# A change to a kernel

A Trainium2 kernel in raw Bass. Each change is traced through the code before it is run; then its result is given, and at the end why.

## The inputs

The reference program's inputs, by name, type and shape:

~~~text
L0_attn_X: float32 [4, 1024, 128]
L0_attn_Wq: float32 [128, 1024]
L0_attn_Wk: float32 [128, 1024]
L0_attn_Wv: float32 [128, 1024]
L0_attn_Wpost: float32 [1024, 128]
L0_ffn_router_w: float32 [8, 128]
L0_ffn_w1: float32 [8, 128, 256]
L0_ffn_w2: float32 [8, 256, 128]
L0_c: float32 [4, 128]
L0_wmod: float32 [128, 768]
L1_attn_Wq: float32 [128, 128]
L1_attn_Wk: float32 [128, 128]
L1_attn_Wv: float32 [128, 128]
L1_attn_Wo: float32 [128, 128]
L1_ffn_gate_w: float32 [8, 128]
L1_ffn_w1: float32 [8, 128, 128]
L1_ffn_b1: float32 [8, 128]
L1_ffn_w2: float32 [8, 128, 128]
L1_ffn_b2: float32 [8, 128]
L1_ffn_w3: float32 [8, 128, 128]
L1_ffn_b3: float32 [8, 128]
L1_ffn_sw1: float32 [256, 128]
L1_ffn_sw2: float32 [256, 128]
L1_ffn_sw3: float32 [128, 256]
L1_c: float32 [4, 128]
L1_wmod: float32 [128, 768]
L2_attn_wq: float32 [128, 32]
L2_attn_bq: float32 [32]
L2_attn_wqc: float32 [32, 0]
L2_attn_bqc: float32 [0]
L2_attn_wqr: float32 [128, 128]
L2_attn_bqr: float32 [128]
L2_attn_wkv: float32 [128, 32]
L2_attn_bkv: float32 [32]
L2_attn_wkr: float32 [128, 128]
L2_attn_bkr: float32 [128]
L2_attn_wkc: float32 [32, 0]
L2_attn_bkc: float32 [0]
L2_attn_wv: float32 [32, 128]
L2_attn_bv: float32 [128]
L2_attn_wo: float32 [128, 128]
L2_attn_bo: float32 [128]
L2_ffn_ln_gamma: float32 [128]
L2_ffn_ln_beta: float32 [128]
L2_ffn_abel_w: float32 [128, 128]
L2_ffn_abel_b: float32 [128]
L2_ffn_moe_gate_w: float32 [128, 8]
L2_ffn_moe_gate_b: float32 [8]
L2_ffn_ew1: float32 [8, 128, 256]
L2_ffn_eb1: float32 [8, 256]
L2_ffn_ew2: float32 [8, 256, 128]
L2_ffn_eb2: float32 [8, 128]
L2_ffn_gens: float32 [3, 128, 128]
L2_ffn_gc_w: float32 [256, 1]
L2_ffn_gc_b: float32 [1]
L2_c: float32 [4, 128]
L2_wmod: float32 [128, 768]
L3_attn_Wq_w: float32 [128, 128]
L3_attn_Wq_b: float32 [128]
L3_attn_Wk_w: float32 [128, 128]
L3_attn_Wk_b: float32 [128]
L3_attn_Wv_w: float32 [128, 128]
L3_attn_Wv_b: float32 [128]
L3_attn_Wo_w: float32 [128, 128]
L3_attn_Wo_b: float32 [128]
L3_attn_Ww_w: float32 [16, 128]
L3_attn_Ww_b: float32 [16]
L3_attn_Wr_w: float32 [16, 128]
L3_attn_Wr_b: float32 [16]
L3_ffn_gate_w: float32 [8, 128]
L3_ffn_gate_b: float32 [8]
L3_ffn_w1: float32 [8, 512, 128]
L3_ffn_b1: float32 [8, 512]
L3_ffn_w2: float32 [8, 128, 512]
L3_ffn_b2: float32 [8, 128]
L3_c: float32 [4, 128]
L3_wmod: float32 [128, 768]
~~~

## The kernel

This version passes the check below. Parts that the changes do not touch are left out, as marked.

~~~python
from contextlib import ExitStack
import concourse.bass as bass
from concourse import mybir
F32 = mybir.dt.float32
F32R = mybir.dt.float32r
BF16 = mybir.dt.bfloat16
I32 = mybir.dt.int32
U32 = mybir.dt.uint32
ALU = mybir.AluOpType
ACT = mybir.ActivationFunctionType
AX = mybir.AxisListType.X
P = 128
BATCH = 4
SEQ = 1024
TILES = SEQ // P
NT = BATCH * TILES
TOK = BATCH * SEQ
LAYERS = 4
CH = 512
NCH = TOK // CH
EXPERTS = 8
EPS = 1e-5
SHIFT_A, SCALE_A, GATE_A, SHIFT_B, SCALE_B, GATE_B = range(6)
class Memory:
    pass
def bcast(ap, n):
    return ap.unsqueeze(2).broadcast_to((*ap.shape, n))
# ... lines 28 to 31 left out
    s_v = sem("mod_vector_steps")
# ... lines 33 to 54 left out
            def _(act):
                act.wait_ge(s_c, 16 * (1 + LAYERS))
                act.activation(cs[:], cT[:], ACT.Silu).then_inc(s_silu, 1)
            @block.tensor
            def _(pe):
                pe.wait_ge(s_c, 16 * (1 + LAYERS))
                pe.wait_ge(s_silu, 1)
                for l in range(LAYERS):
                    for j in range(6):
                        mm = pe.matmul(mod_ps[:, (l * 6 + j) * BATCH:(l * 6 + j + 1) * BATCH],
                                       wmod[:, l, j * P:(j + 1) * P], cs[:, l * BATCH:(l + 1) * BATCH],
                                       start=True, stop=True)
                mm.then_inc(s_mm, 1)
# ... lines 68 to 80 left out
def norm_transpose(nc, t, sem, name, layer, shift, scale, load=None):
    add = not t.first
    t.first = False
    s_yt = sem(f"{name}_res_transposed")
    s_add = sem(f"{name}_res_added")
    s_st, s_mv = sem(f"{name}_ln_statistics"), sem(f"{name}_ln_mean_variance")
    s_var, s_v = sem(f"{name}_ln_variance"), sem(f"{name}_ln_vector_steps")
    s_sd = sem(f"{name}_ln_deviation")
    s_xn = sem(f"{name}_ln_normalised")
    s_tr = sem(f"{name}_ln_transposed")
    s_ht = sem(f"{name}_ln_modulated")
    half = TILES // 2
    STEPS = 6
    with ExitStack() as ctx:
# ... lines 95 to 99 left out
        with nc.Block() as block:
            if load is not None:
                @block.sync
                def _(sp):
                    load(sp)
            @block.vector
            def _(dve):
                def statistics(b):
# ... lines 108 to 114 left out
                    for i in range(b * TILES, (b + 1) * TILES):
                        dve.bn_stats(st[:, i, :], t.X[:, i, :]).then_inc(s_st, 1)
                def mean_variance(b):
                    dve.wait_ge(s_st, (b + 1) * TILES)
                    for i in range(b * TILES, (b + 1) * TILES):
                        dve.bn_aggr(mv[:, i, :], st[:, i, :]).then_inc(s_mv, 1)
                    dve.wait_ge(s_mv, (b + 1) * TILES)
                    tl = slice(b * TILES, (b + 1) * TILES)
                    dve.tensor_scalar(sc[:, VAR, tl], mv[:, tl, 1], EPS, None, ALU.add).then_inc(s_var, 1)
                def normalise(b):
                    tl = slice(b * TILES, (b + 1) * TILES)
                    v = b * STEPS
                    def done(instruction):
                        nonlocal v
                        v += 1
                        instruction.then_inc(s_v, 1)
                        dve.wait_ge(s_v, v)
# ... lines 132 to 148 left out
            def _(act):
                def modulate(b):
                    for c in (2 * b, 2 * b + 1):
                        act.wait_ge(s_tr, c + 1)
                        act.activation(t.HT[:, c * CH:(c + 1) * CH], t.PS[:, 4 + c % 4, :], ACT.Identity,
                                       bias=t.MOD[:, layer, shift, b:b + 1],
                                       scale=t.MOD[:, layer, scale, b:b + 1]).then_inc(s_ht, 1)
# ... lines 156 to 164 left out
            def _(pe):
                def turn_back(b):
                    for c in (2 * b, 2 * b + 1):
                        if c >= 4:
                            pe.wait_ge(s_add, c - 3)
                        for i in range(half):
                            mm = pe.transpose(t.PS[:, c % 4, i * P:(i + 1) * P],
                                              t.YT[:, (c * half + i) * P:(c * half + i + 1) * P], t.ident[:])
                        mm.then_inc(s_yt, 1)
                def turn(b):
                    for c in (2 * b, 2 * b + 1):
                        pe.wait_ge(s_xn, (c + 1) * half)
                        if c >= 4:
                            pe.wait_ge(s_ht, c - 3)
                        for i in range(half):
                            mm = pe.transpose(t.PS[:, 4 + c % 4, i * P:(i + 1) * P], xn[:, c * half + i, :], t.ident[:])
                        mm.then_inc(s_tr, 1)
                if add:
                    turn_back(0)
                for b in range(BATCH):
                    if add and b + 1 < BATCH:
                        turn_back(b + 1)
# ... lines 187 to 220 stand in the diff
    s_lg = sem(f"{name}_logits")
    s_v = sem(f"{name}_route_vector_steps")
    s_e = sem(f"{name}_route_exponentials")
    s_tr = sem(f"{name}_route_transposed")
    s_gt = sem(f"{name}_route_copied")
    s_parts = sem(f"{name}_route_parts_ready")
    shape = [P, NT, EXPERTS]
    with ExitStack() as ctx:
        def sb(n, s, dt=F32):
            return ctx.enter_context(nc.sbuf_tensor(f"{name}_{n}", s, dt))
        lg, rest = sb("lg", shape), sb("rest", shape)
        top, first, second = sb("top", shape), sb("first", shape), sb("second", shape)
        where, wheref = sb("where", shape, U32), sb("wheref", [P, NT, 2])
        w = sb("w", shape)
        ratio, total, share = sb("ratio", [P, NT]), sb("total", [P, NT]), sb("share", [P, NT])
        g = sb("g", [P, NT, 4, EXPERTS], BF16)
        logits_ps = t.PS[:, 0, 0:NT * EXPERTS].rearrange("p (i e) -> p i e", e=EXPERTS)
        gt_ps = [t.PS[:, 1 + b, :].bitcast(BF16) for b in range(BATCH)]
        with nc.Block() as block:
            @block.tensor
            def _(pe):
                for i in range(NT):
                    mm = pe.matmul(logits_ps[:, i, :], src[:, i * P:(i + 1) * P], router, start=True, stop=True)
                mm.then_inc(s_lg, 1)
                pe.wait_ge(s_parts, 1)
                for b in range(BATCH):
# ... lines 247 to 249 left out
                    mm.then_inc(s_tr, 1)
            @block.scalar
            def _(act):
                if kind == SOFTMAX_TOP2:
                    act.wait_ge(s_v, 3)
                    act.activation(lg[:], lg[:], ACT.Exp).then_inc(s_e, 1)
# ... lines 256 to 258 left out
                for b in range(BATCH):
                    act.wait_ge(s_tr, b + 1)
                    act.activation(t.GT[0:GATE_ROWS, b * SEQ:(b + 1) * SEQ], gt_ps[b][0:GATE_ROWS, 0:SEQ],
                                   ACT.Copy).then_inc(s_gt, 1)
            @block.vector
            def _(dve):
                v = 0
                def done(instruction):
                    nonlocal v
                    v += 1
                    instruction.then_inc(s_v, 1)
                    dve.wait_ge(s_v, v)
                dve.wait_ge(s_lg, 1)
# ... lines 272 to 282 left out
                last = None
                for i in range(NT):
                    last = dve.max(top[:, i], lg[:, i])
# ... lines 286 to 290 left out
                for i in range(NT):
                    last = dve.max_index(where[:, i], top[:, i], lg[:, i])
                done(last)
                done(dve.tensor_copy(wheref[:], where[:, :, 0:2]))
                places = t.iota8[:].unsqueeze(1).broadcast_to(shape)
# ... lines 296 to 318 left out
def experts(nc, t, sem, name, src, acc, hid, w1_d, w2_d, b1_d, b2_d, act_fn, gate_at):
# ... lines 320 to 324 left out
    s_up = sem(f"{name}_first_products")
    s_relu = sem(f"{name}_relu")
    s_h = sem(f"{name}_hidden_ready")
    s_y = sem(f"{name}_second_products")
    s_gp = sem(f"{name}_gate_rows")
# ... lines 330 to 332 left out
    with ExitStack() as ctx:
        def sb(n, s, dt=F32):
            return ctx.enter_context(nc.sbuf_tensor(f"{name}_{n}", s, dt))
        w1 = [sb(f"w1_{k}", [P, hid]) for k in range(2)]
        w2 = [sb(f"w2_{k}", [P, hid // P, P]) for k in range(2)]
# ... lines 338 to 341 left out
        gate = sb("gate", [P, 2, CH])
        gated = sb("gated", [P, 2, CH])
        up_ps = [t.PS[:, 2 * k:2 * k + 2, :] for k in range(2)]
        g_ps = [t.PS[:, 4 + k, :] for k in range(2)]
        y_ps = [t.PS[:, 6 + k, :] for k in range(2)]
        with nc.Block() as block:
            @block.sync
            def _(sp):
                def load(e, k):
                    sp.dma_start(w1[k][:], w1_d[bass.ds(e, 1)].rearrange("a p f -> p (a f)")).then_inc(s_w[k], 16)
                    sp.dma_start(w2[k][:], w2_d[bass.ds(e, 1)].rearrange("a (j p) f -> p (a j) f", p=P)).then_inc(s_w[k], 16)
                    if b1_d is not None:
                        sp.dma_start(b1[k][:], b1_d[bass.ds(e, 1)].rearrange("a p j -> p (a j)")).then_inc(s_w[k], 16)
                        sp.dma_start(b2[k][:], b2_d[bass.ds(e, 1)].rearrange("a p o -> p (a o)")).then_inc(s_w[k], 16)
# ... lines 356 to 364 left out
            def _(pe):
# ... lines 366 to 380 left out
                def down(i, u, part):
# ... lines 382 to 390 left out
                with pe.Fori(0, EXPERTS // 2) as i:
                    steps = [(u, part) for u in range(units) for part in range(parts)]
# ... lines 393 to 400 left out
            def _(act):
                act.sem_inc(s_g, 2)
                with act.Fori(0, EXPERTS // 2) as i:
                    for u in range(units):
                        k = u // NCH
                        for part in range(parts):
# ... lines 407 to 411 left out
                            else:
                                act.wait_ge(s_y, i * units * parts + n + 1)
                                for j in range(2):
                                    m = 2 * part + j
                                    a = act.activation(h[:, n % 2, j, :], up_ps[n % 2][:, j, :], act_fn,
                                                       bias=b1[k][:, m:m + 1])
# ... lines 418 to 423 left out
            def _(dve):
# ... lines 425 to 433 left out
                def weigh(i, u):
# ... lines 435 to 437 left out
                    if b2_d is None:
                        dve.tensor_tensor(gated[:, u % 2], y_ps[u % 2], gate[:, u % 2], ALU.mult).then_inc(s_t, 1)
                    else:
                        dve.scalar_tensor_tensor(gated[:, u % 2], y_ps[u % 2], b2[u // NCH][:, 0:1],
                                                 gate[:, u % 2], ALU.add, ALU.mult).then_inc(s_t, 1)
# ... lines 443 to 460 left out
def gate_in_place(nc, t, sem, name, layer, gate):
    s = sem(f"{name}_gate_applied")
    with nc.Block() as block:
        @block.vector
        def _(dve):
            for b in range(BATCH):
                y = t.YT[:, b * SEQ:(b + 1) * SEQ]
                dve.tensor_scalar(y, y, t.MOD[:, layer, gate, b:b + 1], None, ALU.mult).then_inc(s, 1)
            dve.wait_ge(s, BATCH)
def open_gates(nc, t, sem, name, d, ctx, router, bias=None, norm=None):
# ... lines 471 to 475 left out
    s_c, s_k = sem(f"{name}_gates_cleared"), sem(f"{name}_gate_constants_ready")
    with nc.sbuf_tensor(f"{name}_sel_f32", [P, 2 * EXPERTS, P], F32) as sel:
        def load(sp):
            sp.dma_start(router_sb[:], router).then_inc(s, 16)
            sp.dma_start(sel[:], d["gate_rows"]).then_inc(s, 16)
            sp.dma_start(t.iota8[:], d["iota8"]).then_inc(s, 16)
            if bias is not None:
                sp.dma_start(bias_sb[:], bias.broadcast_to((P, EXPERTS))).then_inc(s, 16)
        if norm is not None:
            norm(load)
        with nc.Block() as block:
            if norm is None:
                @block.sync
                def _(sp):
                    load(sp)
            @block.gpsimd
            def _(pool):
                pool.memset(t.GT[:], 0.0).then_inc(s_c, 1)
                pool.wait_ge(s_c, 1)
            @block.vector
            def _(dve):
                dve.wait_ge(s, 48 if bias is None else 64)
                dve.tensor_copy(t.ident_bf[:], t.ident[:]).then_inc(s_k, 1)
                dve.tensor_copy(t.Sel[:], sel[:]).then_inc(s_k, 1)
                dve.wait_ge(s_k, 2)
    return router_sb[:], None if bias is None else bias_sb[:]
def ffn0(nc, t, sem, d):
    with ExitStack() as ctx:
        router, _ = open_gates(nc, t, sem, "f0", d, ctx, d["L0_router"],
                               norm=lambda load: norm_transpose(nc, t, sem, "f0", 0, SHIFT_B, SCALE_B, load))
# ... lines 506 to 519 stand in the diff
    s_gp = sem(f"{name}_gate_rows")
    s_g = sem(f"{name}_gates_ready")
    s_xs = sem(f"{name}_scaled_inputs")
    s_up = sem(f"{name}_first_products")
    s_h = sem(f"{name}_hidden_ready")
    s_x3 = sem(f"{name}_third_ready")
    s_y = sem(f"{name}_second_products")
    s_t = sem(f"{name}_products_taken")
    s_a = sem(f"{name}_added")
    with ExitStack() as ctx:
        def sb(n, s, dt=F32):
            return ctx.enter_context(nc.sbuf_tensor(f"{name}_{n}", s, dt))
        w = [sb(f"w_{k}", [P, 3, P]) for k in range(2)]
        bias = [sb(f"b_{k}", [P, 3]) for k in range(2)]
        gate = sb("gate", [P, 2, 2, CH])
        xs, h, x3, prod = sb("xs", [P, 2, CH]), sb("h", [P, 2, CH]), sb("x3", [P, 2, CH]), sb("prod", [P, 2, CH])
        up_ps = [t.PS[:, 2 * k:2 * k + 2, :] for k in range(2)]
        g_ps = t.PS[:, 4:6, :]
        y_ps = [t.PS[:, 6 + k, :] for k in range(2)]
        with nc.Block() as block:
            @block.sync
            def _(sp):
                def load(e, k):
                    sp.dma_start(w[k][:], w_d[bass.ds(e, 1)].rearrange("a p j f -> p (a j) f")).then_inc(s_w[k], 16)
                    sp.dma_start(bias[k][:], b_d[bass.ds(e, 1)].rearrange("a p j -> p (a j)")).then_inc(s_w[k], 16)
                for k in range(2):
                    load(k, k)
                with sp.Fori(0, EXPERTS // 2 - 1) as i:
                    for k in range(2):
                        sp.wait_ge(s_y, (2 * i + k + 1) * NCH + 2)
# ... lines 550 to 552 left out
            def _(pe):
                def spread(i, u, k, c):
# ... lines 555 to 559 left out
                    mm.then_inc(s_gp, 1)
                def up(i, u):
# ... lines 562 to 569 left out
                    mm.then_inc(s_up, 1)
                def down(i, u):
                    pe.wait_ge(s_h, i * units + u + 3)
                    pe.wait_ge(s_t, i * units + u + 1)
                    pe.matmul(y_ps[u % 2], w[u // NCH][:, 2, :], h[:, u % 2, :], start=True, stop=True).then_inc(s_y, 1)
# ... lines 575 to 584 left out
            def _(act):
                act.sem_inc(s_g, 1)
                act.sem_inc(s_h, 2)
                with act.Fori(0, EXPERTS // 2) as i:
# ... lines 589 to 593 left out
                    for u in range(units):
# ... lines 595 to 598 left out
                        act.activation(h[:, u % 2], up_ps[u % 2][:, 0, :], ACT.Silu,
                                       bias=bias[u // NCH][:, 0:1]).then_inc(s_h, 1)
# ... lines 601 to 642 left out
def shared_expert(nc, t, sem, name, src, acc, d):
    s_w = sem(f"{name}_shared_weights_loaded")
    s_u1, s_u2 = sem(f"{name}_shared_up1"), sem(f"{name}_shared_up2")
    s_si, s_m = sem(f"{name}_shared_silu"), sem(f"{name}_shared_product")
    s_y, s_a = sem(f"{name}_shared_down"), sem(f"{name}_shared_added")
    with ExitStack() as ctx:
        def sb(n, s, dt=F32):
            return ctx.enter_context(nc.sbuf_tensor(f"{name}_{n}", s, dt))
# ... lines 651 to 657 left out
            def _(sp):
                sp.dma_start(w[:], d["L1_shared"]).then_inc(s_w, 16)
            @block.tensor
            def _(pe):
                def down(c):
                    pe.wait_ge(s_m, c + 1)
                    if c >= 2:
                        pe.wait_ge(s_a, c - 1)
                    for j in range(2):
                        mm = pe.matmul(y[c % 2], w[:, 4 + j, :], m[:, c % 2, j, :], start=(j == 0), stop=(j == 1))
                    mm.then_inc(s_y, 1)
# ... lines 669 to 683 left out
            def _(act):
                for c in range(NCH):
                    act.wait_ge(s_u1, c + 1)
                    if c >= 2:
                        act.wait_ge(s_m, c - 1)
                    act.activation(silu[:, c % 2], u1[c % 2], ACT.Silu).then_inc(s_si, 1)
# ... lines 690 to 706 left out
        router, _ = open_gates(nc, t, sem, "f1", d, ctx, d["L1_router"],
                               norm=lambda load: norm_transpose(nc, t, sem, "f1", 1, SHIFT_B, SCALE_B, load))
# ... lines 709 to 712 left out
ROTATIONS = 3
SQUARINGS = 16
TAYLOR = [1.0, 1.0, 1 / 2, 1 / 6, 1 / 24, 1 / 120, 1 / 720, 1 / 5040, 1 / 40320, 1 / 362880]
THETA = 0.5
def matrix_exponentials(nc, t, sem, d):
    s_in, s_v, s_mm = sem("expm_loaded"), sem("expm_vector_steps"), sem("expm_products")
    s_sq = sem("expm_squarings")
    FIRST = 22
    shape = [P, 2 * ROTATIONS, P]
    with ExitStack() as ctx:
        def sb(n, s, dt=F32):
            return ctx.enter_context(nc.sbuf_tensor(f"expm_{n}", s, dt))
# ... lines 725 to 727 left out
        ones = sb("ones", [P, P])
        norm, thr, flag = sb("norm", [P, ROTATIONS]), sb("thr", [P, 1]), sb("flag", [P, ROTATIONS])
        inv = sb("inv", [P, ROTATIONS])
        table = sb("table", [P, 2, SQUARINGS + 1])
# ... lines 732 to 735 left out
            def _(sp):
                sp.dma_start(b1[:], d["L2_gens"]).then_inc(s_in, 16)
                sp.dma_start(table[:], d["expm_table"]).then_inc(s_in, 16)
# ... lines 739 to 768 left out
                def done(instruction):
                    nonlocal v
                    v += 1
                    instruction.then_inc(s_v, 1)
                    dve.wait_ge(s_v, v)
# ... lines 774 to 820 left out
def norm_features(nc, t, sem, xn, d):
    s_in, s_one = sem("n2_loaded"), sem("n2_ones_ready")
    s_mean, s_c, s_sq = sem("n2_means"), sem("n2_centred"), sem("n2_squares")
    s_var, s_v, s_sd, s_xn = sem("n2_variances"), sem("n2_vector_steps"), sem("n2_deviation"), sem("n2_normalised")
    with ExitStack() as ctx:
        def sb(n, s, dt=F32):
            return ctx.enter_context(nc.sbuf_tensor(f"n2_{n}", s, dt))
        affine, ones = sb("affine", [P, 2]), sb("ones", [P, P])
# ... lines 829 to 833 left out
            def _(sp):
                sp.dma_start(affine[:], d["L2_norm"]).then_inc(s_in, 16)
# ... lines 836 to 867 left out
                def done(instruction):
                    nonlocal v
                    v += 1
                    instruction.then_inc(s_v, 1)
                    dve.wait_ge(s_v, v)
# ... lines 873 to 896 left out
def mix(nc, t, sem, xn, d):
    s_in, s_w = sem("m2_loaded"), sem("m2_mix_weights_ready")
    s_p, s_a, s_m = sem("m2_products"), sem("m2_abel_ready"), sem("m2_moe_ready")
    s_z, s_g, s_v = sem("m2_mix_logits"), sem("m2_mix_gates"), sem("m2_vector_steps")
    with ExitStack() as ctx:
        def sb(n, s, dt=F32):
            return ctx.enter_context(nc.sbuf_tensor(f"m2_{n}", s, dt))
# ... lines 904 to 908 left out
            def _(sp):
                sp.dma_start(wa[:], d["L2_abel_w"]).then_inc(s_in, 16)
                sp.dma_start(ba[:], d["L2_abel_b"]).then_inc(s_in, 16)
                sp.dma_start(mw[:], d["L2_mix_w"]).then_inc(s_in, 16)
                sp.dma_start(mb[:], d["L2_mix_b"].broadcast_to((P, 1))).then_inc(s_in, 16)
# ... lines 914 to 982 left out
        router, bias = open_gates(nc, t, sem, "f2", d, ctx, d["L2_router"], d["L2_router_b"])
# ... lines 984 to 987 left out
HEADS = 16
HD = P // HEADS
def attention3(nc, t, sem, d):
    Q, K, V, W, R = 0, P, 2 * P, 3 * P, 3 * P + HEADS
    COLS = 3 * P + 2 * HEADS
    s_in, s_p, s_qkv = sem("a3_loaded"), sem("a3_projected"), sem("a3_biased")
    s_v, s_act, s_s = sem("a3_vector_steps"), sem("a3_scalar_steps"), sem("a3_scores")
    s_sv, s_o = sem("a3_weighted_values"), sem("a3_heads_out")
    s_tr, s_ot, s_y, s_yt = sem("a3_transposed"), sem("a3_transposes_copied"), sem("a3_output"), sem("a3_gated")
    with ExitStack() as ctx:
        def sb(n, s, dt=F32):
            return ctx.enter_context(nc.sbuf_tensor(f"a3_{n}", s, dt))
        w, bias = sb("w", [P, COLS]), sb("bias", [P, COLS])
# ... lines 1001 to 1008 left out
        def load(sp):
            sp.dma_start(w[:], d["L3_qkvwr"]).then_inc(s_in, 16)
            sp.dma_start(bias[:], d["L3_qkvwr_b"].broadcast_to((P, COLS))).then_inc(s_in, 16)
            sp.dma_start(wo[:], d["L3_wo"]).then_inc(s_in, 16)
            sp.dma_start(bo[:], d["L3_bo"]).then_inc(s_in, 16)
# ... lines 1014 to 1042 left out
            def _(act):
                act.wait_ge(s_v, 1)
                act.activation(nrm[:], n2[:], ACT.Sqrt).then_inc(s_act, 1)
                act.activation(qkv[:, :, W:COLS], qkv[:, :, W:COLS], ACT.Sigmoid).then_inc(s_act, 1)
                for c in range(NCH):
                    act.wait_ge(s_tr, c + 1)
                    act.activation(ot[:, c * CH:(c + 1) * CH], t.PS[:, 4 + c % 2, :], ACT.Copy).then_inc(s_ot, 1)
# ... lines 1050 to 1052 left out
                def done(instruction):
                    nonlocal v
                    v += 1
                    instruction.then_inc(s_v, 1)
                    dve.wait_ge(s_v, v)
# ... lines 1058 to 1121 left out
            def _(pool):
                FIRST, EACH = 9, 3
                for s in range(BATCH):
                    pool.wait_ge(s_s, s + 3)
                    pool.wait_ge(s_v, FIRST + 2 + EACH * s)
                    pool.tensor_tensor(sv[:].rearrange("p s (h e) -> p (s h) e", e=HD),
                                       qkv[:, :, V:W].rearrange("p i (h e) -> p i h e", e=HD),
                                       bcast(score[:], HD), ALU.mult).then_inc(s_sv, 1)
def causal_attention(nc, t, sem, name, layer, w_d, rows, rope_d, bias_d, down_d, scale):
# ... lines 1131 to 1133 left out
    LAG, RING, STACKS = 2, 4, 3
# ... lines 1135 to 1212 left out
    s_in, s_cst, s_ones = sem(f"{name}_loaded"), sem(f"{name}_constants"), sem(f"{name}_ones_set")
# ... lines 1214 to 1224 left out
    s_rx, s_rc = sem(f"{name}_rotary_products"), sem(f"{name}_sums_inverted")
    with ExitStack() as ctx:
        def sb(n, s, dt=F32):
            return ctx.enter_context(nc.sbuf_tensor(f"{name}_{n}", s, dt))
        split = nc.dram_tensor(f"{name}_split", [2, 2, 2 * GROUPS, 2, 2 * HD, SEQ], F32, kind="Internal").ap()
        w, rope = sb("w", [P, 6, P]), sb("rope", [P, 2, SEQ])
        bias, wd, bd = sb("bias", [P, 6]), sb("wd", [P, 32]), sb("bd", [32, 1])
# ... lines 1232 to 1246 left out
        def load(sp):
            sp.dma_start(w[:], w_d).then_inc(s_in, 16)
            sp.dma_start(rope[:], rope_d).then_inc(s_in, 16)
            sp.dma_start(mask[:], rows["causal"]).then_inc(s_in, 16)
            if biased:
                sp.dma_start(bias[:], bias_d[0]).then_inc(s_in, 16)
                sp.dma_start(wd[:], down_d).then_inc(s_in, 16)
                sp.dma_start(bd[:], bias_d[1]).then_inc(s_in, 16)
        LOADED = 16 * (6 if biased else 3)
# ... lines 1256 to 1588 left out
def attention0(nc, t, sem, d):
    WIDE = 64
    PAIRS = HEADS // 2
    NS, NB = 8, 16
# ... lines 1593 to 1603 left out
    s_rc = sem("a0_sums_inverted")
# ... lines 1605 to 1608 left out
    s_ge, s_y, s_yt, s_z = sem("a0_gelu"), sem("a0_output"), sem("a0_gated"), sem("a0_input_added")
    with ExitStack() as ctx:
        def sb(n, s, dt=F32):
            return ctx.enter_context(nc.sbuf_tensor(f"a0_{n}", s, dt))
        wqk, wv, wo = sb("wqk", [P, 2, 2, P]), sb("wv", [P, P]), sb("wo", [P, PAIRS, P])
        ones = sb("ones", [P, WIDE])
# ... lines 1615 to 1626 left out
        first, second = [], []
# ... lines 1628 to 1635 left out
        def load(sp):
            sp.dma_start(wqk[:], d["L0_qk"][0]).then_inc(s_wq, 16)
            sp.dma_start(wv[:], d["L0_v"][0]).then_inc(s_wv, 16)
            sp.dma_start(wo[:], d["L0_post"]).then_inc(s_wo, 16)
        norm_transpose(nc, t, sem, "a0", 0, SHIFT_A, SCALE_A, load)
        with nc.Block() as block:
# ... lines 1642 to 1756 left out
            def _(act):
# ... lines 1758 to 1762 left out
                def exponentiate(J, c, n):
                    j, i = n // 4, n % 4
                    act.wait_ge(s_mx, J * 2 * NS + NS * c + n + 1)
                    act.activation(probs[c][:, j, i, :], score_ps[n % 2], ACT.Exp,
                                   bias=nmax[:, NS * c + n:NS * c + n + 1],
# ... lines 1768 to 1806 left out
            def _(dve):
                def split_low(J, k):
                    h, r = k // 2, k % 2
                    dve.wait_ge(s_hi, J * 4 + k + 1)
                    if r == 0:
                        rows = qs[WIDE:, h, :]
# ... lines 1813 to 1821 left out
                def invert_sums(it, c):
# ... lines 1823 to 1825 left out
                    dve.reciprocal(rec[:, c], sums[:, c]).then_inc(s_rc, 1)
# ... lines 1827 to 1837 left out
                dve.sem_inc(s_rc, 1)
# ... lines 1839 to 1843 left out
                with dve.Fori(0, BATCH) as b:
# ... lines 1845 to 1868 left out
                    dve.wait_ge(s_y, b + 1)
                    for c in range(2):
                        y = t.YT[:, bass.ds(b * SEQ + c * CH, CH)]
                        dve.tensor_tensor(y, t.PS[:, 6 + c, :], t.HT[:, bass.ds(b * SEQ + c * CH, CH)],
                                          ALU.add).then_inc(s_z, 1)
                    for c in range(2):
                        dve.wait_ge(s_z, b * 2 + c + 1)
                        y = t.YT[:, bass.ds(b * SEQ + c * CH, CH)]
                        dve.tensor_scalar(y, y, t.MOD[:, 0, GATE_A, bass.ds(b, 1)], None, ALU.mult).then_inc(s_yt, 1)
def program(nc, d, out):
    with ExitStack() as ctx:
        def sb(name, shape, dt=F32):
            return ctx.enter_context(nc.sbuf_tensor(name, shape, dt))
        in_use = []
        def sem(name):
            in_use.append(nc.alloc_semaphore(name))
            return in_use[-1]
        def clear_semaphores():
            nc.clear_and_free_semaphores(in_use)
            nc.all_engine_barrier()
            in_use.clear()
        t = Memory()
        t.first = True
        t.X, t.HT, t.YT = sb("X", [P, NT, P]), sb("HT", [P, TOK]), sb("YT", [P, TOK])
        t.MOD, t.iota8 = sb("MOD", [P, LAYERS, 6, BATCH]), sb("iota8", [P, EXPERTS])
# ... lines 1894 to 1904 stand in the diff
        return np.asarray(inputs[name])
    def c(x):
        return np.ascontiguousarray(x)
    out = {"L0_attn_X": c(a("L0_attn_X")),
           "c_T": c(np.concatenate([a(f"L{l}_c") for l in range(LAYERS)]).T)}
    for l in range(LAYERS):
        out[f"L{l}_wmod"] = c(a(f"L{l}_wmod"))
    out["ident"] = np.eye(P, dtype=np.float32)
    out["iota8"] = np.tile(np.arange(EXPERTS, dtype=np.float32), (P, 1))
    sel = np.zeros((P, 2 * EXPERTS, P), np.float32)
    for e in range(EXPERTS):
        for k in range(3):
            sel[k * EXPERTS + e, e] = 1.0
        sel[3 * EXPERTS + e, EXPERTS + e] = 1.0
    out["gate_rows"] = sel
    def heads(name):
        return a(name).reshape(P, 8, 2, 64).transpose(1, 0, 2, 3)
    wrap = np.arange(9) % 8
    qk = np.stack([heads("L0_attn_Wq"), heads("L0_attn_Wk")], 3)
    out["L0_qk"] = c(np.concatenate([qk, qk], 4)[wrap])
    out["L0_v"] = c(a("L0_attn_Wv").reshape(P, 8, P).transpose(1, 0, 2)[wrap])
# ... lines 1926 to 1937 left out
    table = np.stack([THETA * 2.0 ** np.arange(SQUARINGS + 1), 2.0 ** -np.arange(SQUARINGS + 1)])
# ... lines 1939 to 1953 left out
    order = f.reshape(HEADS // 4, 2, 2, HD).transpose(0, 2, 3, 1).reshape(-1)
# ... lines 1955 to 1960 left out
    out["L1_attn_w"] = c(np.stack([q[:, order], q[:, order ^ 1], k[:, order], k[:, order ^ 1],
                              a("L1_attn_Wv").T, a("L1_attn_Wo").T], 1))
    two = np.float32(1.0) / np.float32(10000.0) ** (np.arange(0, P, 2, dtype=np.float32) / np.float32(P))
    out["L2_rope"] = rope(two[f % (P // 2)], f < P // 2)[order]
    swap = (f + P // 2) % P
    q, k = a("L2_attn_wqr"), a("L2_attn_wkr")
    v = np.zeros((P, P), np.float32)
    v[0:32], v[32] = a("L2_attn_wv"), a("L2_attn_bv")
    out["L2_attn_w"] = c(np.stack([q[:, order], q[:, swap[order]], k[:, order], k[:, swap[order]], v, a("L2_attn_wo")], 1))
    qb, kb = a("L2_attn_bqr"), a("L2_attn_bkr")
    out["L2_attn_b"] = c(np.stack([qb[order], qb[swap[order]], kb[order], kb[swap[order]], a("L2_attn_bv"), a("L2_attn_bo")], 1))
    out["L2_down"] = c(a("L2_attn_wkv"))
    out["L2_latent_b"] = c(a("L2_attn_bkv"))[:, None]
    names = ("Wq", "Wk", "Wv", "Ww", "Wr")
    out["L3_qkvwr"] = c(np.concatenate([a(f"L3_attn_{n}_w").T for n in names], 1))
    out["L3_qkvwr_b"] = c(np.concatenate([a(f"L3_attn_{n}_b") for n in names]))[None]
    out["L3_wo"] = c(a("L3_attn_Wo_w").T)
    out["L3_bo"] = c(a("L3_attn_Wo_b"))[:, None]
    out["L3_router"] = c(a("L3_ffn_gate_w").T)
    out["L3_router_b"] = c(a("L3_ffn_gate_b"))[None]
    out["L3_w1"] = c(a("L3_ffn_w1").transpose(0, 2, 1))
# ... lines 1982 to 1987 stand in the diff
    import concourse.bacc as _bacc
    from concourse.bass_utils import run_bass_kernel_spmd as _run
    arrays = {f"in_{k}": v for k, v in layout(inputs).items()}
    nc = _bacc.Bacc("TRN2", target_bir_lowering=False, num_devices=1)
    d = {k[3:]: nc.dram_tensor(k, v.shape, mybir.dt.from_np(v.dtype), kind="ExternalInput").ap()
         for k, v in arrays.items()}
    out = nc.dram_tensor("out", (BATCH, SEQ, P), F32, kind="ExternalOutput").ap()
    program(nc, d, out)
    r = _run(nc, [arrays], core_ids=[0])
    return _np.asarray(r.results[0]["out"])
~~~

## The check

Each version is built for the chip and then run in the instruction-level simulator with its race detector on. The run must end, and the outputs must be finite and agree with the reference within bounds. A version can fail by a data race, a semaphore race, a deadlock, NaN or inf, wrong values, a read of memory that it has not written, or a refusal by the build. The simulator fills memory that was never written with NaN and refuses most reads of bytes that still belong to an earlier tile.

## Change 1, to the kernel above

~~~diff
--- before.py
+++ after.py
@@ -187,34 +187,6 @@
                     if b:
                         turn(b - 1)
                 turn(BATCH - 1)
-def last_residual(nc, t, sem, out):
-    s_tr, s_add, s_out = sem("last_transposed"), sem("last_added"), sem("last_stored")
-    half = TILES // 2
-    with nc.Block() as block:
-        @block.tensor
-        def _(pe):
-            for c in range(NCH):
-                if c >= 4:
-                    pe.wait_ge(s_add, c - 3)
-                for i in range(half):
-                    mm = pe.transpose(t.PS[:, c % 4, i * P:(i + 1) * P],
-                                      t.YT[:, (c * half + i) * P:(c * half + i + 1) * P], t.ident[:])
-                mm.then_inc(s_tr, 1)
-        @block.vector
-        def _(dve):
-            for c in range(NCH):
-                dve.wait_ge(s_tr, c + 1)
-                x = t.X[:, c * half:(c + 1) * half, :]
-                dve.tensor_tensor(x, t.PS[:, c % 4, :].rearrange("p (i f) -> p i f", f=P), x,
-                                  ALU.add).then_inc(s_add, 1)
-        @block.sync
-        def _(sp):
-            for c in range(NCH):
-                b, h = c // 2, c % 2 * (SEQ // 2)
-                sp.wait_ge(s_add, c + 1)
-                sp.dma_start(out[b, h:h + SEQ // 2].rearrange("(i p) f -> p i f", p=P),
-                             t.X[:, c * half:(c + 1) * half, :]).then_inc(s_out, 16)
-            sp.wait_ge(s_out, 16 * NCH)
 GATE_ROWS = 4 * EXPERTS
 TOP2_SOFTMAX, SOFTMAX_TOP2, TOP1 = range(3)
 def route(nc, t, sem, name, src, router, bias, kind):
@@ -506,14 +478,307 @@
         route(nc, t, sem, "f0", t.HT, router, None, TOP2_SOFTMAX)
         experts(nc, t, sem, "f0", t.HT, t.YT, 2 * P, d["L0_w1"], d["L0_w2"], None, None, None, 0)
         gate_in_place(nc, t, sem, "f0", 0, GATE_B)
-def ffn3(nc, t, sem, d):
+def ffn3(nc, t, sem, d, out):
+    HID, SLOT, NAME = 4, 256, "f3"
+    USED = (TOK + EXPERTS * (SLOT - 1)) // SLOT
+    HALVES, RING = SLOT // P, 4
+    W1, W2 = HID * P + HID, HID * P + P
+    s_in, s_wt = sem("f3_constants_loaded"), sem("f3_weights_loaded")
+    s_k = sem("f3_constants_converted")
+    s_lg, s_v = sem("f3_logits"), sem("f3_route_vector_steps")
+    s_rt, s_rc = sem("f3_rows_transposed"), sem("f3_rows_copied")
+    s_m, s_ct, s_pf = sem("f3_choices"), sem("f3_counted"), sem("f3_ranked")
+    s_tx, s_sl = sem("f3_experts_of_tiles"), sem("f3_slots_found")
+    s_gx, s_gp, s_gb = sem("f3_gates_widened"), sem("f3_gate_rows_made"), sem("f3_gate_rows_copied")
+    s_sc = sem("f3_rows_scattered")
+    s_xl = [sem(f"f3_slots_loaded_{k}") for k in range(RING)]
+    s_tr, s_xt = sem("f3_slots_transposed"), sem("f3_slots_copied")
+    s_w1, s_w2 = sem("f3_first_weights_picked"), sem("f3_second_weights_picked")
+    s_up, s_dn = sem("f3_first_products"), sem("f3_second_products")
+    s_ha, s_hd = sem("f3_hidden_by_scalar"), sem("f3_hidden_by_vector")
+    s_y = sem("f3_rows_biased")
+    s_ys = [sem(f"f3_rows_stored_{k}") for k in range(2)]
+    s_gt = [sem(f"f3_rows_gathered_{b}") for b in range(BATCH)]
+    s_ga, s_ad, s_out = sem("f3_rows_gated"), sem("f3_rows_added"), sem("f3_output_stored")
     with ExitStack() as ctx:
-        router, bias = open_gates(nc, t, sem, "f3", d, ctx, d["L3_router"], d["L3_router_b"],
-                                  norm=lambda load: norm_transpose(nc, t, sem, "f3", 3, SHIFT_B, SCALE_B, load))
-        route(nc, t, sem, "f3", t.HT, router, bias, TOP1)
-        experts(nc, t, sem, "f3", t.HT, t.YT, 4 * P, d["L3_w1"], d["L3_w2"], d["L3_b1"], d["L3_b2"],
-                ACT.Relu, EXPERTS)
-        gate_in_place(nc, t, sem, "f3", 3, GATE_B)
+        def sb(n, s, dt=F32):
+            return ctx.enter_context(nc.sbuf_tensor(f"{NAME}_{n}", s, dt))
+        xs = nc.dram_tensor("f3_slots_in", [USED * SLOT, P], F32, kind="Internal").ap()
+        ys = nc.dram_tensor("f3_slots_out", [USED * SLOT, P], F32, kind="Internal").ap()
+        router, bias = sb("router", [P, EXPERTS]), sb("bias", [P, EXPERTS])
+        w1, w2 = sb("w1", [P, EXPERTS, W1]), sb("w2", [P, EXPERTS, W2])
+        w1s, w2s = sb("w1s", [P, 2, W1]), sb("w2s", [P, 2, W2])
+        table = sb("table", [P, P + NT + EXPERTS * EXPERTS + TOK // SLOT + USED])
+        before = table[:, 0:P]
+        before_tile = table[0:NT, P:P + NT]
+        before_expert = table[:, P + NT:P + NT + EXPERTS * EXPERTS].rearrange("p (a b) -> p a b", b=EXPERTS)
+        steps = table[:, P + NT + EXPERTS * EXPERTS:P + NT + EXPERTS * EXPERTS + TOK // SLOT]
+        places = table[:, P + NT + EXPERTS * EXPERTS + TOK // SLOT:]
+        tri, ones = sb("tri", [P, P], BF16), sb("ones", [P, P], BF16)
+        shape = [P, NT, EXPERTS]
+        lg, top, where, wheref = sb("lg", shape), sb("top", shape), sb("where", shape, U32), sb("wheref", [P, NT])
+        mine = sb("mine", shape, BF16)
+        cnt, ahead = sb("cnt", [NT, EXPERTS], BF16), sb("ahead", [NT, NT, EXPERTS], BF16)
+        many = sb("many", [P, EXPERTS, TOK // SLOT])
+        tiles, lower, first, ends = (sb("tiles", [P, EXPERTS]), sb("lower", [P, EXPERTS, EXPERTS]),
+                                     sb("first", [P, EXPERTS]), sb("ends", [P, EXPERTS]))
+        past, owner, owner_i = sb("past", [P, USED, EXPERTS]), sb("owner", [P, USED]), sb("owneri", [P, USED], I32)
+        pos, slotf, slot = sb("pos", shape), sb("slotf", [P, NT]), sb("slot", [P, NT], U32)
+        wide, gate = sb("wide", [P, BATCH, P]), sb("gate", [P, BATCH, P])
+        xr, xt = sb("xr", [P, RING, HALVES, P]), sb("xt", [P, 2, SLOT])
+        h, y = sb("h", [P, 2, HID, SLOT]), sb("y", [P, 2, HALVES, P])
+        rows = t.YT[:].rearrange("p (i f) -> p i f", f=P)
+        back = t.HT[:].rearrange("p (i f) -> p i f", f=P)
+        logits_ps = t.PS[:, 0, 0:NT * EXPERTS].rearrange("p (i e) -> p i e", e=EXPERTS)
+        rank_ps = t.PS[:, 5, 0:NT * EXPERTS].rearrange("p (i e) -> p i e", e=EXPERTS)
+        cnt_ps, total_ps = t.PS[0:NT, 6, 0:EXPERTS], t.PS[:, 6, 16:16 + EXPERTS]
+        gate_ps = t.PS[:, 7, :]
+        xt_ps = [t.PS[:, k, 0:SLOT] for k in range(2)]
+        up_ps = [t.PS[:, 2 + 2 * k:4 + 2 * k, :].rearrange("p b (j f) -> p (b j) f", f=SLOT) for k in range(2)]
+        y_ps = [t.PS[:, 6 + k, 0:SLOT].rearrange("p (a f) -> p a f", f=P) for k in range(2)]
+        def load(sp):
+            sp.dma_start(router[:], d["L3_router"]).then_inc(s_in, 16)
+            sp.dma_start(bias[:], d["L3_router_b"].broadcast_to((P, EXPERTS))).then_inc(s_in, 16)
+            sp.dma_start(t.iota8[:], d["iota8"]).then_inc(s_in, 16)
+            sp.dma_start(table[:], d["L3_table"]).then_inc(s_in, 16)
+            sp.dma_start(w1[:, :, HID * P:], d["L3_b1"].rearrange("e p j -> p e j")).then_inc(s_wt, 16)
+            sp.dma_start(w2[:, :, HID * P:], d["L3_b2"].rearrange("e p o -> o e p").broadcast_to((P, EXPERTS, P))
+                         ).then_inc(s_wt, 16)
+            sp.dma_start(w1[:, :, 0:HID * P], d["L3_w1"].rearrange("e p f -> p e f")).then_inc(s_wt, 16)
+            for e in range(EXPERTS):
+                sp.dma_start(w2[:, e, 0:HID * P].rearrange("p (j f) -> p j f", f=P),
+                             d["L3_w2"][e].rearrange("(j p) f -> p j f", p=P)).then_inc(s_wt, 16)
+        LOADED, WEIGHTS = 64, 16 * (3 + EXPERTS)
+        norm_transpose(nc, t, sem, NAME, 3, SHIFT_B, SCALE_B, load)
+        with nc.Block() as block:
+            @block.sync
+            def _(sp):
+                def fetch(n):
+                    sp.dma_start(xr[:, n % RING], xs[n * SLOT:(n + 1) * SLOT].rearrange("(a p) f -> p a f", p=P)
+                                 ).then_inc(s_xl[n % RING], 16)
+                sp.wait_ge(s_sc, 16 * NT)
+                for n in range(RING):
+                    fetch(n)
+                for n in range(USED):
+                    if n + RING < USED:
+                        sp.wait_ge(s_tr, n + 1)
+                        fetch(n + RING)
+                    sp.wait_ge(s_y, n + 1)
+                    sp.dma_start(ys[n * SLOT:(n + 1) * SLOT].rearrange("(a p) f -> p a f", p=P), y[:, n % 2]
+                                 ).then_inc(s_ys[n % 2], 16)
+                half = TILES // 2
+                for c in range(NCH):
+                    b, r = c // 2, c % 2 * (SEQ // 2)
+                    sp.wait_ge(s_ad, c + 1)
+                    sp.dma_start(out[b, r:r + SEQ // 2].rearrange("(i p) f -> p i f", p=P),
+                                 t.X[:, c * half:(c + 1) * half, :]).then_inc(s_out, 16)
+                sp.wait_ge(s_out, 16 * NCH)
+            @block.gpsimd
+            def _(pool):
+                pool.wait_ge(s_rc, NCH)
+                pool.wait_ge(s_sl, 1)
+                for i in range(NT):
+                    pool.indirect_dma_start(xs, bass.IndirectOffsetOnAxis(ap=slot[:, i:i + 1], axis=0),
+                                            rows[:, i, :], None).then_inc(s_sc, 16)
+                pool.wait_ge(s_rt, NCH)
+                for k in range(2):
+                    pool.wait_ge(s_ys[k], 16 * ((USED + 1 - k) // 2))
+                for i in range(NT):
+                    pool.indirect_dma_start(back[:, i, :], None, ys,
+                                            bass.IndirectOffsetOnAxis(ap=slot[:, i:i + 1], axis=0)
+                                            ).then_inc(s_gt[i // TILES], 16)
+            @block.tensor
+            def _(pe):
+                pe.wait_ge(s_in, LOADED)
+                for i in range(NT):
+                    mm = pe.matmul(logits_ps[:, i, :], t.HT[:, i * P:(i + 1) * P], router[:], start=True, stop=True)
+                mm.then_inc(s_lg, 1)
+                for c in range(NCH):
+                    if c >= 4:
+                        pe.wait_ge(s_rc, c - 3)
+                    for k in range(4):
+                        i = 4 * c + k
+                        mm = pe.transpose(t.PS[:, 1 + c % 4, k * P:(k + 1) * P], t.HT[:, i * P:(i + 1) * P], t.ident[:])
+                    mm.then_inc(s_rt, 1)
+                pe.wait_ge(s_gx, 1)
+                for b in range(BATCH):
+                    mm = pe.matmul(gate_ps[:, b * P:(b + 1) * P], wide[:, b, :], t.ident[:], start=True, stop=True)
+                mm.then_inc(s_gp, 1)
+                pe.wait_ge(s_k, 2)
+                pe.wait_ge(s_m, 1)
+                for e in range(EXPERTS):
+                    mm = pe.matmul(cnt_ps[:, e:e + 1], mine[:, :, e], ones[:, 0:1], start=True, stop=True)
+                mm.then_inc(s_ct, 1)
+                pe.matmul(rank_ps, tri[:], mine[:], start=True, stop=False)
+                pe.wait_ge(s_m, 2)
+                pe.matmul(total_ps, ones[0:NT, :], cnt[:], start=True, stop=True).then_inc(s_ct, 1)
+                pe.wait_ge(s_m, 3)
+                pe.matmul(rank_ps, ones[0:NT, :], ahead[:], start=False, stop=True).then_inc(s_pf, 1)
+                def turn(n):
+                    pe.wait_ge(s_xl[n % RING], 16 * (n // RING + 1))
+                    if n >= 2:
+                        pe.wait_ge(s_xt, n - 1)
+                    for a in range(HALVES):
+                        mm = pe.transpose(xt_ps[n % 2][:, a * P:(a + 1) * P], xr[:, n % RING, a, :], t.ident[:])
+                    mm.then_inc(s_tr, 1)
+                def up(n):
+                    pe.wait_ge(s_xt, n + 1)
+                    pe.wait_ge(s_w1, n + 1)
+                    if n >= 2:
+                        pe.wait_ge(s_ha, n - 1)
+                        pe.wait_ge(s_hd, n - 1)
+                    for m in range(HID):
+                        mm = pe.matmul(up_ps[n % 2][:, m, :], w1s[:, n % 2, m * P:(m + 1) * P], xt[:, n % 2, :],
+                                       start=True, stop=True)
+                        if m % 2:
+                            mm.then_inc(s_up, 1)
+                def down(n):
+                    pe.wait_ge(s_ha, n + 1)
+                    pe.wait_ge(s_hd, n + 1)
+                    pe.wait_ge(s_w2, n + 1)
+                    if n >= 2:
+                        pe.wait_ge(s_y, n - 1)
+                    for a in range(HALVES):
+                        for m in range(HID):
+                            mm = pe.matmul(y_ps[n % 2][:, a, :], h[:, n % 2, m, a * P:(a + 1) * P],
+                                           w2s[:, n % 2, m * P:(m + 1) * P], start=(m == 0), stop=(m == HID - 1))
+                    mm.then_inc(s_dn, 1)
+                pe.wait_ge(s_tx, 1)
+                pe.wait_ge(s_sl, 1)
+                pe.wait_ge(s_gb, 1)
+                turn(0)
+                for n in range(USED):
+                    if n + 1 < USED:
+                        turn(n + 1)
+                    up(n)
+                    if n:
+                        down(n - 1)
+                down(USED - 1)
+            @block.scalar
+            def _(act):
+                for c in range(NCH):
+                    act.wait_ge(s_rt, c + 1)
+                    act.activation(rows[:, 4 * c:4 * c + 4, :], t.PS[:, 1 + c % 4, :].rearrange("p (i f) -> p i f", f=P),
+                                   ACT.Copy).then_inc(s_rc, 1)
+                act.wait_ge(s_gp, 1)
+                act.activation(gate[:].rearrange("p b f -> p (b f)"), gate_ps, ACT.Copy).then_inc(s_gb, 1)
+                act.wait_ge(s_tx, 1)
+                act.wait_ge(s_wt, WEIGHTS)
+                def pick(n):
+                    e = act.value_load(owner_i[0:1, n:n + 1], min_val=0, max_val=EXPERTS - 1)
+                    if n >= 2:
+                        act.wait_ge(s_up, 2 * (n - 1))
+                        act.wait_ge(s_ha, n - 1)
+                        act.wait_ge(s_hd, n - 1)
+                    act.activation(w1s[:, n % 2, :], w1[:, bass.ds(e, 1), :].rearrange("p a f -> p (a f)"),
+                                   ACT.Copy).then_inc(s_w1, 1)
+                def copy(n):
+                    act.wait_ge(s_tr, n + 1)
+                    if n >= 2:
+                        act.wait_ge(s_up, 2 * (n - 1))
+                    act.activation(xt[:, n % 2, :], xt_ps[n % 2], ACT.Copy).then_inc(s_xt, 1)
+                pick(0)
+                copy(0)
+                for n in range(USED):
+                    if n + 1 < USED:
+                        pick(n + 1)
+                        copy(n + 1)
+                    act.wait_ge(s_up, 2 * n + 1)
+                    if n >= 2:
+                        act.wait_ge(s_dn, n - 1)
+                    for m in range(HID // 2):
+                        a = act.activation(h[:, n % 2, m, :], up_ps[n % 2][:, m, :], ACT.Relu,
+                                           bias=w1s[:, n % 2, HID * P + m:HID * P + m + 1])
+                    a.then_inc(s_ha, 1)
+            @block.vector
+            def _(dve):
+                v = 0
+                def done(instruction):
+                    nonlocal v
+                    v += 1
+                    instruction.then_inc(s_v, 1)
+                    dve.wait_ge(s_v, v)
+                dve.wait_ge(s_in, LOADED)
+                dve.tensor_copy(tri[:], before).then_inc(s_k, 1)
+                dve.memset(ones[:], 1.0).then_inc(s_k, 1)
+                dve.tensor_copy(wide[:], bcast(t.MOD[:, 3, GATE_B, :], P)).then_inc(s_gx, 1)
+                dve.wait_ge(s_lg, 1)
+                done(dve.tensor_tensor(lg[:], logits_ps, bias[:].unsqueeze(1).broadcast_to(shape), ALU.add))
+                for i in range(NT):
+                    last = dve.max(top[:, i], lg[:, i])
+                done(last)
+                for i in range(NT):
+                    last = dve.max_index(where[:, i], top[:, i], lg[:, i])
+                done(last)
+                done(dve.tensor_copy(wheref[:], where[:, :, 0]))
+                dve.tensor_tensor(mine[:], t.iota8[:].unsqueeze(1).broadcast_to(shape), bcast(wheref[:], EXPERTS),
+                                  ALU.is_equal).then_inc(s_m, 1)
+                dve.wait_ge(s_ct, 1)
+                dve.tensor_copy(cnt[:], cnt_ps).then_inc(s_m, 1)
+                dve.wait_ge(s_m, 2)
+                dve.tensor_tensor(ahead[:], bcast(before_tile, EXPERTS),
+                                  cnt[:].unsqueeze(1).broadcast_to([NT, NT, EXPERTS]), ALU.mult).then_inc(s_m, 1)
+                dve.wait_ge(s_ct, 2)
+                done(dve.tensor_tensor(many[:], bcast(total_ps, TOK // SLOT),
+                                       steps.unsqueeze(1).broadcast_to([P, EXPERTS, TOK // SLOT]), ALU.is_gt))
+                done(dve.tensor_reduce(tiles[:], many[:], AX, ALU.add))
+                done(dve.tensor_tensor(lower[:], before_expert, tiles[:].unsqueeze(1).broadcast_to([P, EXPERTS, EXPERTS]),
+                                       ALU.mult))
+                done(dve.tensor_reduce(first[:], lower[:], AX, ALU.add))
+                done(dve.tensor_tensor(ends[:], first[:], tiles[:], ALU.add))
+                dve.wait_ge(s_pf, 1)
+                done(dve.scalar_tensor_tensor(pos[:], first[:].unsqueeze(1).broadcast_to(shape), float(SLOT), rank_ps,
+                                              ALU.mult, ALU.add))
+                done(dve.tensor_tensor(pos[:], pos[:], mine[:], ALU.mult))
+                done(dve.tensor_reduce(slotf[:], pos[:], AX, ALU.add))
+                dve.tensor_copy(slot[:], slotf[:]).then_inc(s_sl, 1)
+                done(dve.tensor_tensor(past[:], ends[:].unsqueeze(1).broadcast_to([P, USED, EXPERTS]),
+                                       bcast(places, EXPERTS), ALU.is_le))
+                done(dve.tensor_reduce(owner[:], past[:], AX, ALU.add))
+                dve.tensor_scalar(owner_i[:], owner[:], float(EXPERTS - 1), None, ALU.min).then_inc(s_tx, 1)
+                dve.wait_ge(s_tx, 1)
+                dve.wait_ge(s_wt, WEIGHTS)
+                def pick(n):
+                    e = dve.value_load(owner_i[0:1, n:n + 1], min_val=0, max_val=EXPERTS - 1)
+                    if n >= 2:
+                        dve.wait_ge(s_dn, n - 1)
+                        dve.wait_ge(s_y, n - 1)
+                    dve.tensor_copy(w2s[:, n % 2, :], w2[:, bass.ds(e, 1), :].rearrange("p a f -> p (a f)")).then_inc(s_w2, 1)
+                def store(n):
+                    dve.wait_ge(s_dn, n + 1)
+                    dve.wait_ge(s_w2, n + 1)
+                    if n >= 2:
+                        dve.wait_ge(s_ys[n % 2], 16 * (n // 2))
+                    dve.tensor_tensor(y[:, n % 2], y_ps[n % 2],
+                                      w2s[:, n % 2, HID * P:].unsqueeze(1).broadcast_to([P, HALVES, P]),
+                                      ALU.add).then_inc(s_y, 1)
+                pick(0)
+                for n in range(USED):
+                    dve.wait_ge(s_up, 2 * n + 2)
+                    dve.wait_ge(s_w1, n + 1)
+                    if n >= 2:
+                        dve.wait_ge(s_dn, n - 1)
+                    for m in range(HID // 2, HID):
+                        last = dve.tensor_scalar(h[:, n % 2, m, :], up_ps[n % 2][:, m, :],
+                                                 w1s[:, n % 2, HID * P + m:HID * P + m + 1], 0.0, ALU.add, ALU.max)
+                    last.then_inc(s_hd, 1)
+                    if n:
+                        store(n - 1)
+                    if n + 1 < USED:
+                        pick(n + 1)
+                store(USED - 1)
+                dve.wait_ge(s_gb, 1)
+                half = TILES // 2
+                for b in range(BATCH):
+                    dve.wait_ge(s_gt[b], 16 * TILES)
+                    for c in (2 * b, 2 * b + 1):
+                        part = back[:, c * half:(c + 1) * half, :]
+                        dve.tensor_tensor(part, part, gate[:, b, :].unsqueeze(1).broadcast_to([P, half, P]),
+                                          ALU.mult).then_inc(s_ga, 1)
+                    for c in (2 * b, 2 * b + 1):
+                        dve.wait_ge(s_ga, c + 1)
+                        x = t.X[:, c * half:(c + 1) * half, :]
+                        dve.tensor_tensor(x, back[:, c * half:(c + 1) * half, :], x, ALU.add).then_inc(s_ad, 1)
 def glu_experts(nc, t, sem, name, src, acc, w_d, b_d):
     units = 2 * NCH
     s_w = [sem(f"{name}_weights_loaded_{k}") for k in range(2)]
@@ -1894,11 +2159,11 @@
         t.ident, t.ident_bf = sb("ident", [P, P]), sb("ident_bf", [P, P], BF16)
         t.PS = ctx.enter_context(nc.psum_tensor("PS", [P, 8, CH], F32))
         load_and_modulation(nc, t, sem, d)
-        every = [attention0, ffn0, attention1, ffn1, attention2, ffn2, attention3, ffn3]
+        every = [attention0, ffn0, attention1, ffn1, attention2, ffn2, attention3]
         for sublayer in every:
             sublayer(nc, t, sem, d)
             clear_semaphores()
-        last_residual(nc, t, sem, out)
+        ffn3(nc, t, sem, d, out)
 def layout(inputs):
     import numpy as np
     def a(name):
@@ -1982,6 +2247,11 @@
     out["L3_b1"] = c(a("L3_ffn_b1").reshape(EXPERTS, 4, P).transpose(0, 2, 1))
     out["L3_w2"] = c(a("L3_ffn_w2").transpose(0, 2, 1))
     out["L3_b2"] = c(a("L3_ffn_b2"))[:, :, None]
+    order = [np.triu(np.ones((P, P)), 1), np.triu(np.ones((P, NT)), 1),
+             np.broadcast_to(np.tril(np.ones((EXPERTS, EXPERTS)), -1).reshape(-1), (P, EXPERTS * EXPERTS)),
+             np.broadcast_to(256.0 * np.arange(TOK // 256), (P, TOK // 256)),
+             np.broadcast_to(np.arange((TOK + EXPERTS * 255) // 256), (P, (TOK + EXPERTS * 255) // 256))]
+    out["L3_table"] = c(np.concatenate(order, 1).astype(np.float32))
     return out
 def kernel(**inputs):
     import numpy as _np
~~~

### Trace

1. The diff, in order:
   - `last_residual` is removed, with `s_tr`, `s_add`, `s_out`, PSUM banks 0-3 and the output DMAs.
   - `ffn3` is rewritten. It adds DRAM tensors `xs` and `ys` of `[USED * SLOT, P]`, SBUF tensors from `router` to `y`, all eight banks, about 38 semaphores, an indirect scatter and gather on the Pool queue, and the output stores.
   - `program` drops `ffn3` from `every` and calls `ffn3(nc, t, sem, d, out)` last.
   - `layout` adds `L3_table`.

2. Constants. `USED = (4096 + 8*255) // 256` = 6136 // 256 = 23, so `xs` has 5888 rows. The table is 128+32+64+16+23 = 263 columns, and the five host pieces have the same widths. The largest new SBUF tensors are w2 (20480 bytes), w1 (16512) and h (8192). With X, HT and YT at 16 KiB each, the visible sum stays far below 208 KiB.

3. Removed waits. `last_residual` ordered YT to X to `out`. Now `norm_transpose` adds the earlier YT to X. The new tail waits `s_gt[b]`, `s_ga` and `s_ad`, and SP stores X after `s_ad >= c + 1`, then waits `16 * NCH`. The output is covered.

4. Loading. `s_in` gets four DMAs, 64 = LOADED. `s_wt` gets 3+8 = 11 DMAs, 176 = WEIGHTS. Each wait asks for the full total, as the Trainium skill requires of DMA semaphores (DMA page). These counts agree.

5. Ranking arithmetic. `tri[k, m]` is 1 for m > k, so the matmul counts earlier tokens in the tile. `before_tile[j, i]` is 1 for i > j, so the ones matmul over `ahead` adds earlier tiles. Counts reach 128, exact in bf16. `tiles` counts steps 0, 256, ... below the total, which is the ceiling. `first` sums lower experts. Positions are unique and lie below 23*256.

6. Could the open `rank_ps` group lose its partial sum? It is opened in bank 5 with `stop=False`, and the only matmul between is `total_ps` in bank 6. By the Trainium skill's PSUM page a start clears only its own bank, so the group survives. `total_ps` shares bank 6 with `cnt_ps`, but PE first waits `s_m >= 2`, raised by the copy that reads `cnt_ps`.

7. Reuse of banks by the slot loop. Before `turn(0)` PE waits `s_tx`, `s_sl` and `s_gb`. These follow DVE's reads of banks 0, 5 and 6 and ACT's reads of banks 1-4 and 7. In the loop, `up` signals after m=1 and m=3. ACT reads m=0,1 in the first bank while PE writes m=2,3 in the second; DVE reads the second after `2 * n + 2`. The banks do not collide.

8. Slot pipeline, n=0..2.
   - PE runs turn0, turn1, up0; turn2, up1, down0; turn3, up2, down1.
   - ACT runs pick0, copy0, pick1, copy1, relu0, pick2 (needs `s_up` 2, `s_ha` 1, `s_hd` 1), copy2 (needs `s_tr` 3), relu1.
   - turn2 needs only `s_xt` 1 and stands before up1 on PE, so copy2 is fed.
   - DVE runs pick0, h0, pick1, h1, store0, pick2. store0 needs down0, which needs `s_ha` 1, `s_hd` 1 and `s_w2` 1, all raised by then.

   No cycle appears. At n=22, `store` waits `s_ys[0] >= 176`: eleven earlier even stores, correct. SP fetches n+4 after `s_tr >= n + 1`, so the ring slot has been read.

9. Buffer reuse. `xt[n % 2]` is rewritten after `s_up >= 2 * (n - 1)`, `h` after `s_dn >= n - 1`, `w1s` after both hidden signals, and `w2s` after `s_dn` and `s_y`. For n=2 these are 2, 1, 1/1 and 1/1, each meaning slot 0 is finished. ACT's own read of the bias in `w1s` follows `s_up`, which PE raised after `s_w1 >= n + 1`.

10. Pool. The scatter waits `s_rc` 8 and `s_sl` 1. The gather into HT waits `s_rt` 8 (all PE reads of HT done) and `s_ys` totals of 16*12 and 16*11; even slots number 12, odd 11. Scattered rows are distinct, so their order does not matter for data. How the race detector models indirect targets is not stated; no fault is claimed.

11. Gating. `wide` against the identity yields MOD by feature on each row, and bank 7 holds 4*128 columns. DVE multiplies `back` after `s_gb` and `s_gt[b] >= 128`, then adds after `s_ga >= c + 1`. The data agrees.

12. Who writes each byte of `xs` before `fetch` reads it? The only writer is `pool.indirect_dma_start(xs, ...)`: 32 DMAs of 128 rows, 4096 rows. The reader is `xs[n * SLOT:(n + 1) * SLOT]` for n = 0..22, all 5888 rows. Every execution leaves 1792 rows unwritten: the padding at the end of experts' last slots and whole unused slots. No memset and no other DMA touches `xs`, and it is `kind="Internal"`, so no host data fills it.

13. Does a line skip these rows? The loop `for n in range(USED)` is static, and `min` with 7 on `owner` only makes the expert index legal for unused slots. `fetch` carries no bounds. `sp.wait_ge(s_sc, 16 * NT)` orders the scatter but does not fill the holes. Nothing closes the question.

14. Consequence. The unwritten rows are NaN fill; they enter `xr`, then `xt`, `h` and `y`. If the transpose only moves values, NaN stays in padding columns, then padding rows of `ys`, which the gather never selects. The final output could then be finite. The rows are nevertheless read by a DMA and by PE, ACT and DVE, and the check counts a read of unwritten memory as a failure by itself.

15. Remaining places. `value_load` follows `s_tx` on both engines; each DVE instruction has at most one PSUM tensor input; GpSimd touches no PSUM. No builder refusal shows.

16. Weighing. Synchronisation and arithmetic hold where traced. The one certain fault on every schedule is the fetch of 1792 never-written rows of `xs`, met when the early fetches reach the first expert's padding, or at the latest in the unused slots. The forecast is a read of unwritten memory. NaN on the way is its second face, and a pass is possible only if such reads of DRAM are tolerated and NaN remains confined to padding.

Verdict before the run: it reads memory that it has not written, or goes out of bounds (chance of passing: 22 in 100).

### Result

The version produced NaN or inf.

~~~text
NonfiniteError: f3_slots_in has 3200 nan elements, 9.765625%
~~~

## Trying a fix

Step 12 found this fault. The message's 3200 elements are 25 rows of `P`, and 9.765625 % of 32768, one `fetch` of `SLOT * P`. A repair must write every `xs` row before the scatter; zeros also keep the padding finite through `xr`, `h` and `ys`.

~~~diff
--- before.py
+++ after.py
@@ -491,4 +491,5 @@
     s_tx, s_sl = sem("f3_experts_of_tiles"), sem("f3_slots_found")
     s_gx, s_gp, s_gb = sem("f3_gates_widened"), sem("f3_gate_rows_made"), sem("f3_gate_rows_copied")
+    s_zr, s_zx = sem("f3_zeros_ready"), sem("f3_slots_cleared")
     s_sc = sem("f3_rows_scattered")
     s_xl = [sem(f"f3_slots_loaded_{k}") for k in range(RING)]
@@ -557,4 +558,8 @@
                     sp.dma_start(xr[:, n % RING], xs[n * SLOT:(n + 1) * SLOT].rearrange("(a p) f -> p a f", p=P)
                                  ).then_inc(s_xl[n % RING], 16)
+                sp.wait_ge(s_zr, 1)
+                for n in range(USED):
+                    sp.dma_start(xs[n * SLOT:(n + 1) * SLOT].rearrange("(a p) f -> p a f", p=P), xr[:, 0]
+                                 ).then_inc(s_zx, 16)
                 sp.wait_ge(s_sc, 16 * NT)
                 for n in range(RING):
@@ -576,4 +581,6 @@
             @block.gpsimd
             def _(pool):
+                pool.memset(xr[:, 0], 0.0).then_inc(s_zr, 1)
+                pool.wait_ge(s_zx, 16 * USED)
                 pool.wait_ge(s_rc, NCH)
                 pool.wait_ge(s_sl, 1)
~~~

The 23 stores cover all 5888 rows. Pool waits for the full 368 before scattering, and SP refills `xr[:, 0]` only after the scatter's 512, so both reuses are ordered. The patch adds no SBUF and two semaphores. Nothing in it closes a cycle of waits. The larger risk is a fault the NaN hid, above all how the race detector treats 32 unordered scatters whose rows are distinct. Chance of passing: 82 in 100.

The patched version passed the check.

The run confirms that clearing all of `xs` before the scatter removes the failure and that nothing behind it fails; the patched version was not run on a chip. The patch cures the fault and gives up no part of the change; the scatter now also waits for 23 stores. "must write every `xs` row" is too strong: the 1792 rows left unscattered suffice, but they vary with the routing.

## Why change 1 failed

The deciding rule is the check's: memory that was never written holds NaN. It bears on `xs` because that tensor is `kind="Internal"` and the scatter is its only writer. Before the change `ffn3` passed `t.HT` to `experts` directly, so there was no padding to fill.

Harm on a chip is unclear. The gather selects only token slots, and `up` and `down` keep each row separate. If the transpose keeps a leftover NaN in its own column, only padding is affected.

The trace in hindsight. The forecast named a read of unwritten memory; the check reported it as NaN, which step 16 named as "its second face". Step 12 decided it, and the message bears out the padding part of step 16, since the reported fetch was only partly filled.

Step 3 rests on left-out lines for the addition inside `norm_transpose`. Step 14's path of NaN through `xr` to `ys` was conditional and not run: the check stopped at `f3_slots_in`, and in the patched version the padding starts as zeros. The patched version's pass closes, for the simulator, the doubt on the race detector in step 10. Step 8 says that turn2 "needs only `s_xt` 1"; `turn(2)` also waits `s_xl[2] >= 16`, which SP's third fetch raises after the scatter, so the order given there still runs through.

To carry over. When a change packs rows into padded slots through a DRAM scratch tensor, count the rows scattered against the rows the static loop reads back. Look for a fill of the difference that is ordered before the read and, where it also covers rows that are scattered, before the scatter.
